# A change to a kernel

A Trainium2 kernel in raw Bass for eight cores. Each change is traced through the code before it is run; then its result is given, and at the end why.

## The inputs

From the reference program:

~~~python
kernel_name = 'mk_xattn_ffn_d4_seqx_r8_328d9b'
~~~

The reference program's inputs, by name, type and shape, before any split over the cores:

~~~text
x: float32 [32, 64, 128]
ctx_1024: float32 [32, 64, 128]
mask_BxS2_if0: int32 [32, 64]
L0_xattn_Wq: float32 [128, 128]
L0_xattn_bq: float32 [128]
L0_xattn_Wk: float32 [128, 128]
L0_xattn_bk: float32 [128]
L0_xattn_Wv: float32 [128, 128]
L0_xattn_bv: float32 [128]
L0_xattn_Wo: float32 [128, 128]
L0_xattn_bo: float32 [128]
L0_ffn_U1: float32 [128, 32]
L0_ffn_V1: float32 [32, 512]
L0_ffn_b1: float32 [512]
L0_ffn_U2: float32 [512, 32]
L0_ffn_V2: float32 [32, 128]
L0_ffn_b2: float32 [128]
L1_xattn_W_ih: float32 [512, 256]
L1_xattn_W_hh: float32 [512, 128]
L1_xattn_b_ih: float32 [512]
L1_xattn_b_hh: float32 [512]
L1_xattn_Wq: float32 [128, 128]
L1_xattn_Wout: float32 [128, 256]
L1_xattn_b_out: float32 [128]
L1_ffn_up: float32 [8, 256, 128]
L1_ffn_gate: float32 [8, 256, 128]
L1_ffn_down: float32 [8, 128, 256]
L1_ffn_router: float32 [8, 128]
L1_ffn_w_up_s: float32 [256, 128]
L1_ffn_w_gate_s: float32 [256, 128]
L1_ffn_w_down_s: float32 [128, 256]
L2_xattn_igate_kernel: float32 [384, 4]
L2_xattn_igate_bias: float32 [4]
L2_xattn_fgate_kernel: float32 [384, 4]
L2_xattn_fgate_bias: float32 [4]
L2_xattn_outnorm_scale: float32 [128]
L2_ffn_w1: float32 [512, 128]
L2_ffn_conv_w: float32 [512, 1, 3]
L2_ffn_conv_b: float32 [512]
L2_ffn_w2: float32 [128, 512]
L3_xattn_Wk: float32 [128, 128]
L3_xattn_bk: float32 [128]
L3_xattn_Wv: float32 [128, 128]
L3_xattn_bv: float32 [128]
L3_xattn_Wq: float32 [128, 128]
L3_xattn_bq: float32 [128]
L3_xattn_Woff: float32 [80, 128]
L3_xattn_boff: float32 [80]
L3_xattn_Wo: float32 [128, 128]
L3_xattn_bo: float32 [128]
L3_ffn_Wr: float32 [128, 8]
L3_ffn_rb: float32 [8]
L3_ffn_W1: float32 [8, 128, 256]
L3_ffn_W2: float32 [8, 256, 128]
L3_ffn_W3: float32 [8, 128, 256]
L3_ffn_Ws1: float32 [128, 256]
L3_ffn_Ws2: float32 [256, 128]
L3_ffn_Ws3: float32 [128, 256]
~~~

## The kernel

This version passes the check below. Parts that the changes do not touch are left out, as marked.

~~~python
import itertools
import math
import numpy as np
import concourse.bass as bass
import concourse.mybir as mybir
from concourse.bass_utils import run_bass_kernel_spmd
from contextlib import ExitStack
F32 = mybir.dt.float32
BF16 = mybir.dt.bfloat16
I32 = mybir.dt.int32
ALU = mybir.AluOpType
ACT = mybir.ActivationFunctionType
# ... lines 13 to 64 left out
def build(nc, w, mask, out):
    ctx = ExitStack()
    with ctx:
# ... lines 68 to 71 left out
        ps = ctx.enter_context(nc.psum_tensor("ps", [128, 8, 512], F32))
        v, loaded = {}, {}
        tiles = {}
        for pack, parts in PACKS.items():
            tiles[pack] = sb("pack_" + pack, [128, sum(c for _, _, c in parts)])
# ... lines 77 to 113 left out
        LNB = 3
        ln_q, ln_r = sb("ln_q", [128, TOK]), sb("ln_r", [128, TOK])
        ln_centred, ln_squared, ln_var, ln_std, ln_done = [sem("ln_" + s) for s in ("centred", "squared", "var", "std", "done")]
        def ln_index(c, which):
            if (c, which) == (0, 4):
                return 12
            if (c, which) == (1, 0):
                return 11
            return 7 + 5 * c + which
        def ln_tensor(pe, h, n, src, cols, centre="centre", mean="mean", alone=False):
            nc.tensor.matmul(ps[:, LNB, 0:cols], v[centre], src, start=True, stop=True).then_inc(ln_centred, 1)
# ... lines 125 to 127 left out
            nc.tensor.matmul(ps[:, LNB, 256:256 + cols], v[mean], ln_q[:, 0:cols], start=True, stop=True).wait_op(ln_squared, n + 1, GE).then_inc(ln_var, 1)
# ... lines 129 to 132 left out
        ln_log, ln_logs = sem("ln_log"), itertools.count(1)
        table_of = sb("table_of", [128, 16])
        tables = itertools.count()
# ... lines 136 to 138 left out
        def ln_scalar(act, h, n, cols, eps, early=False):
# ... lines 140 to 142 left out
            nc.scalar.activation(ln_q[:, 0:cols], ps[:, LNB, 0:cols], ACT.Square).wait_op(ln_centred, n + 1, GE).then_inc(ln_squared, 1)
            yield h + 1
            r = ln_r[:, 0:cols]
            nc.scalar.activation(r, ps[:, LNB, 256:256 + cols], ACT.Ln, bias=eps[:, :]).wait_op(ln_var, n + 1, GE).then_inc(ln_log, 1)
            nc.scalar.activation(r, r, ACT.Exp, scale=-0.5).wait_op(ln_log, next(ln_logs), GE).then_inc(ln_std, 1)
        def ln_vector(dve, n, cols, dst):
            shape = list(dst.shape)
            c, r = ps[:, LNB, 0:cols], ln_r[:, 0:cols]
            if len(shape) == 3:
                c, r = [a.rearrange("p (a b) -> p a b", a=shape[1]) for a in (c, r)]
            nc.vector.tensor_tensor(dst, c, r, ALU.mult).wait_op(ln_std, n + 1, GE).then_inc(ln_done, 1)
# ... lines 154 to 157 left out
        def lnc_index(n):
            return n - 3 if n < ln_index(0, 4) else 8
        def lnc_bank(n):
            return LNB if n < ln_index(0, 4) else 0
# ... lines 162 to 182 left out
        def lnc_vector(dve, u, n, cols, dst, eps, groups=1):
# ... lines 184 to 192 left out
            nc.vector.tensor_tensor(dst, c, r, ALU.mult).wait_op(lnc_copied, lnc_index(n) + 1, GE).then_inc(ln_done, 1)
# ... lines 194 to 207 left out
        def drain(work):
            for _ in work:
# ... lines 210 to 228 left out
        a1_q8, a1_k8, a1_v8t = [early(GRP, R * 4) for _ in range(3)]
# ... lines 230 to 263 left out
        def a1_scores(pe, h):
            if h == 0:
                pe.wait_ge(a1_proj_copied, 2)
            else:
                pe.wait_ge(a1_rest_copied, A1_NEXT if h == 1 else A1_NEXT + A1_LAST)
                pe.wait_ge(ln_done, 3 if h == 1 else 5)
# ... lines 270 to 390 left out
        def f2_tensor(pe, u, part):
# ... lines 392 to 395 left out
            nc.tensor.matmul(ps[0:RANK, 7, 0:n].rearrange("p (b t) -> p b t", b=B), v["u1"], xn_bt[:, :, t0:t1], start=True,
                             stop=True).wait_op(ln_done, 2 * part + 2, GE).then_inc(f2_p_ready, 1)
# ... lines 398 to 482 left out
        def early_norm(part, which):
            at = EARLY["ln", part, which]
            return {0: at, "v": EARLY["var", part, which], 1: EARLY["done", part, which]}
        def first_tensor(pe):
# ... lines 487 to 497 left out
            for which in (1, 2):
                pe.wait_ge(x_done, done(0, which))
                yield from ln_tensor(pe, 0, which, x_bt[:, :, t0:t1], B * (t1 - t0))
                if which == 1:
# ... lines 502 to 529 left out
        def early_tensor(pe):
            u = EARLY
            for part in (1, 2):
# ... lines 533 to 546 left out
                for which in (1, 2):
                    yield u["ln", part, which]
                    pe.wait_ge(x_done, done(part, which))
                    yield from lnc_tensor(pe, early_norm(part, which), 2 * part + which, x_bt[:, :, t0:t1], B * (t1 - t0))
                    if which == 1:
# ... lines 552 to 608 left out
        l_fill16 = sb("l_fill16", [128, 384], BF16)
# ... lines 610 to 624 left out
        (l_setup, l_scaled, l_pre_ready, l_pre_copied, l_gates_ready, l_tanh_ready, l_uv_ready, l_cell_ready, l_ct_ready, l_tc_ready, l_h_ready, l_scored, l_hp_ready,
         l_max_ready, l_exp_ready, l_pt_ready, l_sum_ready, l_rcp_ready, l_ctx_ready, l_y_ready, l_attn_ready, l_ch_ready, l_zeroed) = [sem("l_" + s) for s in (
             "setup", "scaled", "pre_ready", "pre_copied", "gates_ready", "tanh_ready", "uv_ready", "cell_ready", "ct_ready", "tc_ready", "h_ready", "scored", "hp_ready",
             "max_ready", "exp_ready", "pt_ready", "sum_ready", "rcp_ready", "ctx_ready", "y_ready", "attn_ready", "ch_ready", "zeroed")]
        l_o_ready = sem("l_o_ready")
        w_x, w_a, w_h = [v[k].rearrange("p (j n) -> p j n", j=4) for k in ("w_x", "w_a", "w_h")]
        L_SETUP, L_SCALED = 8, 6
        L_TOTAL, FILL, FILL_BEFORE, FILL_AFTER = 72, 384, 4, 3
        def l_gpsimd(pool):
            for t, value in ((l_bias16, 0.0), (l_ones16, 0.0), (l_zero16, 0.0), (l_hm, 0.0), (l_tt, 0.0)):
                full = t[:, :, :] if len(t.shape) == 3 else t[:, :]
                nc.gpsimd.memset(full, value).then_inc(l_setup, 1)
            nc.gpsimd.memset(l_fill16[:, :], 0.0).then_inc(l_setup, 1)
            have(pool, "lstm")
            nc.gpsimd.tensor_copy(l_rowmask[:, :], v["rowmask"]).then_inc(l_setup, 1)
            nc.gpsimd.tensor_copy(l_colmask[:, :], v["colmask"]).then_inc(l_setup, 1)
            gate_of = lambda t, g: t[:, :, 32 * g:32 * g + 32]
            for ap, by in ((gate_of(w_x, 2), 2.0), (gate_of(w_a, 2), 2.0), (w_h[:, :, 0:64], 0.5), (gate_of(w_h, 3), 0.5), (v["wout_h"], 0.5)):
                nc.gpsimd.tensor_scalar(ap, ap, by, None, ALU.mult).then_inc(l_scaled, 1)
            pstep(pool, nc.gpsimd.tensor_tensor(l_bias[:, :], v["b_ih"], v["b_hh"], ALU.add))
            g = l_bias[:, :].rearrange("p (j n) -> p j n", j=4)[:, :, 64:96]
            pstep(pool, nc.gpsimd.tensor_scalar(g, g, 2.0, None, ALU.mult))
            pool.wait_ge(l_setup, L_SETUP)
            for k in range(3):
                row = slice(32 * k, 32 * k + 1)
                pstep(pool, nc.gpsimd.tensor_copy(l_part[:, :], l_bias[:, :]))
                pstep(pool, nc.gpsimd.tensor_copy(l_bias16[row, :], l_part[row, :]))
                ins = nc.gpsimd.memset(l_ones16[row, :], 1.0)
                pstep(pool, ins)
                if k < 2:
                    pstep(pool, nc.gpsimd.tensor_copy(l_rest[:, :], l_part[:, :]))
                    pstep(pool, nc.gpsimd.tensor_tensor(l_bias[:, :], l_bias[:, :], l_rest[:, :], ALU.subtract))
            nc.gpsimd.engine_nop().then_inc(l_scaled, 1)
        def l_pre_tensor(pe):
            have(pe, "lstm")
            nc.tensor.matmul(ps[:, SC, 0:TOK], v["l_wq"], cT, start=True, stop=True).then_inc(l_pre_ready, 1)
            for k in range(2):
                for b in range(B):
                    keys = cT[:, T * b + 32 * k:T * b + 32 * k + 32]
                    mm = nc.tensor.matmul(ps[32 * b:32 * b + 32, GATES[1], cut(k, 128)], keys, v["wout_c"], start=True, stop=True)
            mm.then_inc(l_pre_ready, 1)
        def l_clear_tensor(pe):
            pe.wait_ge(a1_rest_copied, A1_NEXT)
            pe.wait_ge(l_zeroed, 1)
            pe.wait_ge(l_setup, L_SETUP)
            for bank in GATES:
                nc.tensor.matmul(ps[:, bank, 0:288], l_zero16[:, 0:128], l_zero16[:, :], start=True, stop=True)
            nc.tensor.matmul(ps[:, SC, L_TOTAL:L_TOTAL + 1], v["mean"], l_pone[:, :], start=True, stop=True)
        l_pone = sb("l_pone", [128, 1])
        def l_pre_vector(dve):
            nc.vector.memset(l_pone[:, :], 1.0).then_inc(l_zeroed, 1)
            nc.vector.tensor_scalar(l_cq[:, :], ps[:, SC, 0:TOK], 0.5, None, ALU.mult).wait_op(l_pre_ready, 1, GE).then_inc(l_pre_copied, 1)
            nc.vector.tensor_tensor(l_cw[:, :, :], ps[:, GATES[1], 0:256].rearrange("p (a b) -> p a b", a=2), spread(v["b_out"], 1, 2), ALU.add).wait_op(l_pre_ready, 2, GE).then_inc(l_pre_copied, 1)
        score = ps[:, SC, 0:T + 1]
        hpart = [ps[:, bank, 128:256] for bank in GATES]
        ctxt = [ps[:, bank, 256:288] for bank in GATES]
        total = ps[:, SC, L_TOTAL:L_TOTAL + 1]
        def gates_of(t):
            return ps[:, GATES[t % 2], 0:128]
        def l_gates_x(t):
            g = gates_of(t)
            for j in range(4):
                nc.tensor.matmul(g[32 * j:32 * j + B], xn[:, t:TOK:T], w_x[:, j, :], start=True, stop=False)
            for j in range(4):
                mm = nc.tensor.matmul(g[32 * j:32 * j + B], l_ones16[:, :], l_bias16[:, cut(j, 128)], start=False, stop=t == 0)
            return mm
# ... lines 691 to 696 stand in the diff
                for j in range(4):
                    mm = nc.tensor.matmul(g[32 * j:32 * j + B], l_attn[:, t - 1, 0:B], w_a[:, j, :], start=False, stop=True)
                    if j == 0:
                        mm.wait_op(l_attn_ready, t, GE)
                mm.then_inc(l_gates_ready, 1)
            if t + 1 < T:
                l_gates_x(t + 1)
            l_fill(SHORT.get(3 * t, 0) if pending(3 * t) else FILL_BEFORE)
            for j in range(4):
                nc.tensor.matmul(score[32 * j:32 * j + 32], l_rowmask[:, cut(j, 32)], l_colmask[:, :], start=True, stop=False)
            meanwhile(3 * t)
            for j in range(B):
                mm = nc.tensor.matmul(score[32 * j:32 * j + B, 0:T], l_hm[:, cut(j, B)], l_cq[:, cut(j, T)], start=False, stop=True)
                if j == 0:
                    mm.wait_op(l_h_ready, t + 1, GE)
            mm.then_inc(l_scored, 1)
            for b in range(B):
                mm = nc.tensor.matmul(hpart[t % 2][32 * b:32 * b + 32], l_h[:, b:b + 1].broadcast_to([128, 32]), v["wout_h"], start=True, stop=True)
            mm.then_inc(l_hp_ready, 1)
            if t + 1 < T:
                g = gates_of(t + 1)
                for j in range(4):
                    nc.tensor.matmul(g[32 * j:32 * j + B], l_h, w_h[:, j, :], start=False, stop=False)
            meanwhile(3 * t + 1)
            for j in range(4):
                mm = nc.tensor.matmul(total[32 * j:32 * j + B], v["rowsel"], l_sum[:, :], start=True, stop=True)
                if j == 0:
                    mm.wait_op(l_exp_ready, t + 1, GE)
            mm.then_inc(l_sum_ready, 1)
            pe.wait_ge(l_ch_ready, t + 1)
            for k in range(2):
                for j in range(4):
                    mm = nc.tensor.matmul(ctxt[t % 2][32 * j:32 * j + B], l_pt[:, 32 * k:32 * k + B], l_ch[:, k, cut(j, 32)], start=k == 0, stop=k == 1)
                    if k == j == 0:
                        mm.wait_op(l_pt_ready, t + 1, GE)
            mm.then_inc(l_ctx_ready, 1)
            if pending(3 * t + 2):
                meanwhile(3 * t + 2)
                if 3 * t + 2 in SHORT:
                    pe.wait_ge(l_rcp_ready, t + 1)
                    l_fill(SHORT[3 * t + 2])
            else:
                pe.wait_ge(l_rcp_ready, t + 1)
                l_fill(FILL_AFTER)
        def l_step_vector(dve, t, meanwhile):
            nc.vector.scalar_tensor_tensor(l_uv[:, :, :], l_tt[:, 0:2, :], 1.0, l_tt[:, 2:5:2, :], ALU.add, ALU.mult).wait_op(l_tanh_ready, t + 1, GE).then_inc(l_uv_ready, 1)
            nc.vector.scalar_tensor_tensor(l_tt[:, 4, :], l_uv[:, 1, :], 0.5, l_uv[:, 0, :], ALU.mult, ALU.add).wait_op(l_uv_ready, t + 1, GE).then_inc(l_cell_ready, 1)
            nc.vector.transpose(l_ct[:, :], l_tt[:, 4, :]).wait_op(l_cell_ready, t + 1, GE).then_inc(l_ct_ready, 1)
            begin(nc.vector.transpose(l_ot[:, :], l_tt[:, 3, :]).wait_op(l_o_ready, t + 1, GE))
            dve.wait_ge(v_step, counts["v"])
            nc.vector.scalar_tensor_tensor(l_h, l_ot[:, 0:B], 1.0, l_tc[:, :], ALU.add, ALU.mult).wait_op(l_tc_ready, t + 1, GE).then_inc(l_h_ready, 1)
            meanwhile(3 * t)
            nc.vector.tensor_reduce(l_nmax[:, :], score, AX.X, ALU.max, negate=True).wait_op(l_scored, t + 1, GE).then_inc(l_max_ready, 1)
            nc.vector.tensor_tensor(l_ch[:, :, :], l_cw[:, :, :], spread(hpart[t % 2], 1, 2), ALU.add).wait_op(l_hp_ready, t + 1, GE).then_inc(l_ch_ready, 1)
            nc.vector.transpose(l_pt[:, :], l_p[:, 0:T]).wait_op(l_exp_ready, t + 1, GE).then_inc(l_pt_ready, 1)
            nc.vector.reciprocal(l_rcp[:, :], total).wait_op(l_sum_ready, t + 1, GE).then_inc(l_rcp_ready, 1)
            meanwhile(3 * t + 1)
            nc.vector.transpose(l_attn[:, t, :], l_y[:, :]).wait_op(l_y_ready, t + 1, GE).then_inc(l_attn_ready, 1)
            meanwhile(3 * t + 2)
        def l_step_scalar(act, t, meanwhile):
            nc.scalar.activation(l_tt[:, 0:3, :].rearrange("p a b -> p (a b)"), gates_of(t)[:, 0:96], ACT.Tanh, scale=0.5).wait_op(l_gates_ready, t + 1, GE).then_inc(l_tanh_ready, 1)
            nc.scalar.activation(l_tt[:, 3, :], gates_of(t)[:, 96:128], ACT.Tanh, scale=0.5).then_inc(l_o_ready, 1)
            nc.scalar.activation(l_tc[:, :], l_ct[:, 0:B], ACT.Tanh, scale=0.5).wait_op(l_ct_ready, t + 1, GE).then_inc(l_tc_ready, 1)
            meanwhile(3 * t)
            nc.scalar.activation(l_p[:, :], score, ACT.Exp, bias=l_nmax[:, :], accum_out=l_sum[:, :]).wait_op(l_max_ready, t + 1, GE).then_inc(l_exp_ready, 1)
            meanwhile(3 * t + 1)
# ... lines 763 to 780 left out
        LN_MIX8 = ln_index(2, 0)
# ... lines 782 to 799 left out
        def mx_tensor(pe, h, c):
# ... lines 801 to 804 left out
            nln = ln_index(c, 0)
            pe.wait_ge(ln_done, nln + 1)
            for i in range(tiles_):
                mm = nc.tensor.matmul(ps[0:size, LNB, cut(i, E)], mx_xn[:, cut(i, size)], v["router1"], start=True, stop=True)
# ... lines 809 to 813 left out
            def turn():
                pe.wait_ge(mx_weights, n + 1)
                for i in range(tiles_):
                    mm = nc.tensor.matmul(ps[0:E, LNB, 64 + size * i:64 + size * i + size], mx_wtok[0:size, i, 0:E], mx_ident[0:size, 0:size],
                                          start=True, stop=True)
                mm.then_inc(mx_turned, 1)
            def spread_weight(e):
# ... lines 821 to 824 left out
                nc.tensor.matmul(ps[:, LNB, 0:cols], mx_pick[1][:, e, :], mx_wrow[0:E, 0:cols],
# ... lines 826 to 864 left out
        def mx_vector(dve, h, c, route):
# ... lines 866 to 868 left out
            nln = ln_index(c, 0)
            dve.wait_ge(ln_done, nln + 1)
            def weigh(i):
# ... lines 872 to 876 left out
                else:
                    nc.vector.scalar_tensor_tensor(mx_xw[i % 2][:, 0:cols], ps[:, LNB, 0:cols], 0.5, mx_xn[:, 0:cols],
# ... lines 879 to 891 left out
            yield from route(h, dve, ps[0:size, LNB, 0:tiles_ * E].rearrange("p (j e) -> p j e", e=E), tiles_, size, n)
# ... lines 893 to 896 left out
            nc.vector.tensor_copy(mx_wrow[0:E, 0:cols], ps[0:E, LNB, 64:64 + cols]).then_inc(mx_wrow_ready, 1)
# ... lines 898 to 919 left out
        LAST_UP, LAST_SPREAD, LAST_N = (UP_BANK, 0), (LNB, 1), 2
# ... lines 921 to 924 left out
        def m8_tensor(pe):
# ... lines 926 to 928 left out
            pe.wait_ge(ln_done, LN_MIX8 + 1)
            for i in range(PAIRS):
                mm = nc.tensor.matmul(ps[:, LNB, cut(i, E)], mx_xn[:, cut(i, NB)], v["router2"], start=True, stop=True)
# ... lines 932 to 969 left out
            for i in range(PAIRS):
                mm = nc.tensor.matmul(ps[0:rows, LNB, 64 + NB * i:64 + NB * i + NB], mx_wtok[:, i, :], mx_ident[:, :], start=True, stop=True)
# ... lines 972 to 983 left out
        def m8_vector(dve):
            n, cols, rows = 9 * LAST_N, TOK, PICK_PARTS * E
            have(dve, "moe2")
            dve.wait_ge(ln_done, LN_MIX8 + 1)
# ... lines 988 to 1007 left out
            for stage in m8_route(0, dve, ps[:, LNB, 0:PAIRS * E].rearrange("p (j e) -> p j e", e=E), PAIRS, NB, LAST_N):
# ... lines 1009 to 1012 left out
            nc.vector.tensor_copy(mx_wrow[0:rows, 0:cols], ps[0:rows, LNB, 64:64 + cols]).then_inc(mx_wrow_ready, 1)
# ... lines 1014 to 1032 left out
        def ms_tensor(pe, u):
            tiles_, size, _ = mx_sizes(0)
# ... lines 1035 to 1037 left out
            pe.wait_ge(ln_done, ln_index(0, 0) + 1)
            for i in range(tiles_):
                mm = nc.tensor.matmul(ps[0:size, LNB, cut(i, E)], mx_xn[:, cut(i, size)], v["router1"], start=True, stop=True)
# ... lines 1041 to 1059 left out
            def spread_weight(e):
# ... lines 1061 to 1064 left out
                nc.tensor.matmul(ps[:, LNB, 0:cols], mx_pick[1][:, e, :], mx_wrow[0:E, 0:cols], start=True, stop=True).then_inc(mx_spread, 1)
# ... lines 1066 to 1075 left out
            for i in range(tiles_):
                mm = nc.tensor.matmul(ps[0:E, LNB, 64 + size * i:64 + size * i + size], mx_wtok[0:size, i, 0:E], mx_ident[0:size, 0:size], start=True, stop=True)
# ... lines 1078 to 1097 left out
        def ms_vector(dve, u):
            tiles_, size, _ = mx_sizes(0)
            cols = tiles_ * size
            have(dve, "moe1")
            def weigh(i):
                if i >= 2:
                    dve.wait_ge(mx_up_ready, i - 1)
                nc.vector.scalar_tensor_tensor(mx_xw[i % 2][:, 0:cols], ps[:, LNB, 0:cols], 0.5, mx_xn[:, 0:cols], ALU.mult, ALU.mult).wait_op(mx_spread, i, GE).then_inc(mx_xw_ready, 1)
# ... lines 1106 to 1116 left out
            dve.wait_ge(ln_done, ln_index(0, 0) + 1)
            begin(nc.vector.tensor_copy(logits, ps[0:size, LNB, 0:tiles_ * E].rearrange("p (j e) -> p j e", e=E)).wait_op(mx_routed, 1, GE))
# ... lines 1119 to 1126 left out
            nc.vector.tensor_copy(mx_wrow[0:E, 0:cols], ps[0:E, LNB, 64:64 + cols]).wait_op(mx_turned, 1, GE).then_inc(mx_wrow_ready, 1)
# ... lines 1128 to 1142 left out
        def ms_scalar(act, u):
            cols = B * (RANGE_A[0][1] - RANGE_A[0][0])
            yield u["first"]
            nc.scalar.activation(mx_xw[0][:, 0:cols], mx_xn[:, 0:cols], ACT.Copy, scale=0.5).wait_op(ln_done, ln_index(0, 0) + 1, GE).then_inc(mx_xw_ready, 1)
# ... lines 1147 to 1164 left out
        def m8_route(h, dve, logits, tiles_, size, n):
# ... lines 1166 to 1174 left out
            for k, which in enumerate((m_hot1, m_hot2)):
                step(nc.vector.tensor_tensor(here(m_r), here(which), here(m_logits), ALU.mult))
# ... lines 1177 to 1205 left out
        (l5_set, l5_gates, l5_gcopied, l5_abs, l5_logf_ready, l5_run, l5_gf, l5_rows, l5_nm_ready, l5_qk, l5_mb, l5_fmb, l5_log, l5_d, l5_c, l5_sums, l5_en_ready,
# ... lines 1207 to 1221 left out
            pe.wait_ge(l5_set, L5_SET)
            for i in range(PAIRS):
                mm = nc.tensor.matmul(ps[:, 5, cut(i, 2 * NH)], cT[:, cut(i, KEYS)], gw[:, 1, :], start=True, stop=True)
            mm.then_inc(l5_pre, 1)
        def l5_pre_vector(dve):
            have(dve, "mid")
            src = ps[:, 5, 0:PAIRS * 2 * NH].rearrange("p (i n) -> p i n", i=PAIRS)
            begin(nc.vector.tensor_tensor(l5_gpre[:, :, :], src, spread(v["gb"], 1, PAIRS), ALU.add).wait_op(l5_pre, 1, GE))
        SERIES = [2.0 / (2 * k + 1) for k in range(8)]
        l5_z, l5_z2 = [sb("l5_" + k, [128, PAIRS * NH]) for k in ("z", "z2")]
        l5_q = sb("l5_q", [128, 4, PAIRS * NH])
        l5_even, l5_odd = sb("l5_even", [128, 4]), sb("l5_odd", [128, 4])
        l5_z_ready = sem("l5_z_ready")
        l5_squared = sem("l5_squared")
        def l5_log_gpsimd(pool):
            for k in range(4):
                nc.gpsimd.memset(l5_even[:, k:k + 1], SERIES[2 * k]).then_inc(l5_squared, 1)
                nc.gpsimd.memset(l5_odd[:, k:k + 1], SERIES[2 * k + 1]).then_inc(l5_squared, 1)
            n = PAIRS * NH
            z, z2 = l5_z[:, :], l5_z2[:, :]
            pool.wait_ge(l5_squared, 8)
            pool.wait_ge(l5_z_ready, 1)
            pstep(pool, nc.gpsimd.tensor_tensor(z2, z, z, ALU.mult))
            q = l5_q[:, :, :]
            pstep(pool, nc.gpsimd.tensor_tensor(q, spread(l5_odd[:, :], 2, n), spread(z2, 1, 4), ALU.mult))
            nc.gpsimd.tensor_tensor(z2, z2, z2, ALU.mult).then_inc(l5_squared, 1)
            pstep(pool, nc.gpsimd.tensor_tensor(q, q, spread(l5_even[:, :], 2, n), ALU.add))
            pool.wait_ge(l5_squared, 9)
            odd, even = l5_q[:, 1:4:2, :], l5_q[:, 0:4:2, :]
            pstep(pool, nc.gpsimd.tensor_tensor(odd, odd, spread(z2, 1, 2), ALU.mult))
            nc.gpsimd.tensor_tensor(z2, z2, z2, ALU.mult).then_inc(l5_squared, 1)
            pstep(pool, nc.gpsimd.tensor_tensor(even, even, odd, ALU.add))
            pool.wait_ge(l5_squared, 10)
            low, high = l5_q[:, 0, :], l5_q[:, 2, :]
            pstep(pool, nc.gpsimd.tensor_tensor(high, high, z2, ALU.mult))
            least = l5_z2[:, :].rearrange("p (a b) -> p a b", a=PAIRS)
            nc.gpsimd.tensor_scalar(least, l5_gate[:, :, NH:2 * NH], 0.0, None, ALU.min).then_inc(l5_squared, 1)
            pstep(pool, nc.gpsimd.tensor_tensor(low, low, high, ALU.add))
            pstep(pool, nc.gpsimd.tensor_tensor(low, low, z, ALU.mult))
            pool.wait_ge(l5_squared, 11)
            nc.gpsimd.tensor_tensor(l5_logf[:, :, :], least, low.rearrange("p (a b) -> p a b", a=PAIRS), ALU.subtract).then_inc(l5_logf_ready, 1)
        SCORES = ((1, 1, 2, 2, 2, 0, 0), (2, 1, 0, 0, 0, 1, 4))
        def l5_tensor(pe, u, c):
            a0, a1 = RANGE_A[c]
            nq = 2 * (a1 - a0)
            pe.wait_ge(ln_done, ln_index(c, 1) + 1)
            for i in range(PAIRS):
                mm = nc.tensor.matmul(ps[:, 7, cut(i, 2 * NH)], l5_xn[:, cut(i, KEYS)], gw[:, 0, :], start=True, stop=True)
            mm.then_inc(l5_gates, 1)
            heads = iter([(i, h) for i in range(PAIRS) for h in range(NH)])
            def scores(stage):
                for i, h in (next(heads) for _ in range(SCORES[c][stage])):
                    q = l5_xn_bt[:, 2 * i:2 * i + 2, a0:a1]
                    mm = nc.tensor.matmul(ps[:, 4 + i, cut(h, nq)].rearrange("p (b t) -> p b t", b=2), l5_k[:, i, h, :], q, start=True, stop=True)
                    if h == NH - 1:
                        mm.then_inc(l5_qk, 1)
            scores(0)
            yield u["abs"]
            scores(1)
            yield u["series"]
            scores(2)
            yield u["more"]
            scores(3)
            yield u["still"]
            scores(4)
            yield u["run"]
# ... lines 1288 to 1293 stand in the diff
                    mm = nc.tensor.transpose(ps[0:NH, LNB, TOK * k + KEYS * i:TOK * k + KEYS * i + KEYS], src[:, i, :], ident)
            mm.then_inc(l5_rows, 1)
            scores(6)
            nm_bt = l5_nm[:, :].rearrange("p (b t) -> p b t", b=B)
            fm_bt = l5_fm[:, :].rearrange("p (b t) -> p b t", b=B)
            for i in range(PAIRS):
                for h in range(NH):
                    yield u["pick", NH * i + h]
                    if i == h == 0:
                        pe.wait_ge(l5_nm_ready, c + 1)
                    mm = nc.tensor.matmul(ps[:, 6 + i, cut(h, nq)].rearrange("p (b t) -> p b t", b=2), v["pick128"][:, cut(h, 128)], nm_bt[:, 2 * i:2 * i + 2, a0:a1],
                                          start=True, stop=True)
                mm.then_inc(l5_mb, 1)
            yield u["pick", PAIRS * NH]
            nc.tensor.matmul(ps[:, LNB, 0:PAIRS * nq].rearrange("p (b t) -> p b t", b=B), v["pick32"], fm_bt[:, :, a0:a1], start=True, stop=True).then_inc(l5_fmb, 1)
            for i in range(PAIRS):
                yield u["sums", i]
                pe.wait_ge(l5_c, 2 * c + i + 1)
                for k in range(2):
                    for h in range(NH):
# ... lines 1314 to 1319 stand in the diff
            cols = PAIRS * nq
            gate = l5_gate
            yield u["gates"]
            nc.vector.tensor_tensor(gate[:, :, :], ps[:, 7, 0:PAIRS * 2 * NH].rearrange("p (a b) -> p a b", a=PAIRS), l5_gpre[:, :, :],
                                    ALU.add).wait_op(l5_gates, c + 1, GE).then_inc(l5_gcopied, 1)
            yield u["series"]
            fa, z, z2 = l5_fa[:, :, :], *[t[:, :].rearrange("p (a b) -> p a b", a=PAIRS) for t in (l5_z, l5_z2)]
            if c == 0:
                begin(nc.vector.tensor_scalar(z2, fa, 2.0, None, ALU.add).wait_op(l5_abs, 2, GE))
                step(nc.vector.reciprocal(z2, z2))
                end(nc.vector.tensor_tensor(z, fa, z2, ALU.mult)).then_inc(l5_z_ready, 1)
            else:
                nc.vector.scalar_tensor_tensor(l5_logf[:, :, :], gate[:, :, NH:2 * NH], 0.0, fa, ALU.min, ALU.subtract).wait_op(l5_abs, 2 + 3, GE).then_inc(l5_logf_ready, 1)
            yield u["run"]
            run = ps[:, 7, 64:64 + PAIRS * NH].rearrange("p (a b) -> p a b", a=PAIRS)
            nc.vector.tensor_tensor(l5_g[:, :, :], gate[:, :, 0:NH], run, ALU.subtract).wait_op(l5_run, c + 1, GE).then_inc(l5_gf, 1)
            nc.vector.tensor_copy(l5_f[:, :, :], run).then_inc(l5_gf, 1)
            yield u["scan"]
            begin(nc.vector.tensor_tensor_scan(l5_nm[:, :], v["reset"], ps[0:NH, LNB, 0:TOK], -BIG, ALU.add, ALU.max).wait_op(l5_rows, c + 1, GE))
            yield u["fm"]
            end(nc.vector.tensor_tensor(l5_fm[:, :], ps[0:NH, LNB, TOK:2 * TOK], l5_nm[:, :], ALU.add)).then_inc(l5_nm_ready, 1)
            causal = v["causal"].rearrange("p (b t) -> p b t", b=2)[:, :, a0:a1]
            for i in range(PAIRS):
                e = l5_e[i][:, :, 0:nq]
                yield u["bias", i]
                begin(nc.vector.tensor_tensor(e, ps[:, 6 + i, 0:NH * nq].rearrange("p (h s) -> p h s", h=NH), spread(l5_g[:, i, :], 2, nq), ALU.add).wait_op(l5_mb, 2 * c + i + 1, GE))
                yield u["causal", i]
                end(nc.vector.tensor_tensor(e.rearrange("p h (b t) -> p h b t", b=2), e.rearrange("p h (b t) -> p h b t", b=2), spread(causal, 1, NH), ALU.min)).then_inc(l5_log, 1)
            for i in range(PAIRS):
                e = l5_e[i][:, :, 0:nq]
                yield u["c", i]
                dve.wait_ge(l5_d, 2 * c + i + 1)
                nc.vector.scalar_tensor_tensor(e, ps[:, 4 + i, 0:NH * nq].rearrange("p (h s) -> p h s", h=NH), DH ** -0.5, e, ALU.mult, ALU.mult).wait_op(l5_qk, 2 * c + i + 1, GE).then_inc(l5_c, 1)
            yield u["n"]
            dve.wait_ge(l5_en_ready, c + 1)
            dve.wait_ge(l5_abs_ready, c + 1)
            n = l5_n[:, 0:cols]
            begin(nc.vector.tensor_tensor(n, n, l5_en[:, 0:cols], ALU.max))
            step(nc.vector.tensor_scalar(n, n, 1e-6, None, ALU.add))
            first, second = l5_n[:, 0:cols // 2], l5_n[:, cols // 2:cols]
            yield u["inverse", 0]
            step(nc.vector.reciprocal(first, first))
            yield u["inverse", 1]
            step(nc.vector.reciprocal(second, second))
            yield u["h"]
            end(nc.vector.tensor_tensor(l5_h[:, 0:cols], ps[:, 6, 0:cols], n, ALU.mult)).then_inc(l5_h_ready, 1)
        def l5_scalar(act, u, c):
            a0, a1 = RANGE_A[c]
            nq = 2 * (a1 - a0)
            cols = PAIRS * nq
            f = l5_gate[:, :, NH:2 * NH]
            fa = l5_fa[:, :, :]
            yield u["abs"]
            nc.scalar.activation(fa, f, ACT.Abs).wait_op(l5_gcopied, c + 1, GE).then_inc(l5_abs, 1)
            nc.scalar.activation(fa, fa, ACT.Exp, scale=-1.0).wait_op(l5_abs, 2 * c + 1, GE).then_inc(l5_abs, 1)
            if c == 1:
                nc.scalar.activation(fa, fa, ACT.Ln, bias=1.0).wait_op(l5_abs, 2 + 2, GE).then_inc(l5_abs, 1)
            for i in range(PAIRS):
                e = l5_e[i][:, :, 0:nq]
                yield u["exp", i]
                nc.scalar.activation(e, e, ACT.Exp).wait_op(l5_log, 2 * c + i + 1, GE).then_inc(l5_d, 1)
                if i == 0:
                    yield u["en"]
                    nc.scalar.activation(l5_en[:, 0:cols], ps[:, LNB, 0:cols], ACT.Exp, scale=-1.0).wait_op(l5_fmb, c + 1, GE).then_inc(l5_en_ready, 1)
            yield u["absn"]
            nc.scalar.activation(l5_n[:, 0:cols], ps[:, 6, 256:256 + cols], ACT.Abs).wait_op(l5_sums, 2 * c + 2, GE).then_inc(l5_abs_ready, 1)
        hn = sb("hn", [128, PAIRS * QA])
        def l5_add_vector(dve, c):
            a0, a1 = RANGE_A[c]
            xs = x_bt[:, :, a0:a1]
            nc.vector.scalar_tensor_tensor(xs, hn[:, 0:B * (a1 - a0)].rearrange("p (b t) -> p b t", b=B), v["scale"], xs, ALU.mult, ALU.add).wait_op(ln_done, ln_index(c, 2) + 1, GE).then_inc(x_done, 1)
# ... lines 1391 to 1442 left out
        def b6_tensor(pe, u, c):
# ... lines 1444 to 1446 left out
            pe.wait_ge(ln_done, ln_index(c, 3) + 1)
# ... lines 1448 to 1554 left out
        SPREAD_BANKS, LEAD = ((D7_MISC,), (D7_MISC, LNB, 4, 5)), (1, 3)
# ... lines 1556 to 1561 left out
        def d7_pre_tensor(pe, which, half):
            bank, weight = (4, "k_w") if which == 0 else (A1_LAST_BANK, "v_w")
# ... lines 1564 to 1568 left out
        def d7_pre_vector(dve, which):
            bank, dst, bias, ready = ((4, d7_kr, "k_b", d7_kr_ready), (A1_LAST_BANK, d7_vr, "v_b", d7_vr_ready))[which]
            nc.vector.tensor_tensor(dst[:, :, :], ps[:, bank, :].rearrange("p (b d) -> p b d", b=B), spread(v[bias], 1, B), ALU.add).wait_op(d7_kv, which + 1, GE).then_inc(ready, 1)
# ... lines 1572 to 1599 left out
        def d7_tensor(pe, h, c):
# ... lines 1601 to 1604 left out
            nc.tensor.matmul(ps[:, D7_MISC, 0:NB], v["q_w"], d7_xn[:, :], start=True, stop=True).wait_op(ln_done, ln_index(c, 4) + 1, GE)
# ... lines 1606 to 1747 left out
            return r0, r1, B * (r1 - r0)
        SAMPLED, NORM8, ROUTE8 = 0, 0, 2
        def units_beside():
            u, last = {}, BESIDE - 1
            def put(stage, *groups):
                nonlocal last
                u[stage], last = placed(last, *groups)
            norm = (1, (0,)), (2, ("v",)), (2, (1,))
            put("norm4", *norm)
            items = [(third, ((name, i),)) for i in range(1, len(ITEMS)) for third, name in ((0, "gate"), (1, "product"), (2, "up"))]
            put("mix4", (0, ("first",)), (1, ("best", "hot")), (2, ("up0",)), *items, (0, ("last", "add")))
            put("norm5", *norm)
            put("lstm5", (0, ("gates",)), (1, ("abs",)), (2, ("series",)), (0, ("more",)), (2, ("still",)), (0, ("run",)), (2, ("rows", "scan")), (0, ("fm",)),
                (2, [("pick", 0), ("pick", 1), ("pick", 2)]), (0, [("pick", 3), ("pick", 4), ("pick", 5), ("bias", 0)]), (1, [("causal", 0)]),
                (2, [("pick", 6), ("pick", 7), ("bias", 1), ("exp", 0)]), (0, [("pick", 8), ("causal", 1)]), (1, [("c", 0), ("exp", 1)]), (2, ["en", ("c", 1)]),
                (0, [("sums", 0), ("sums", 1)]), (1, ("absn", "n")), (2, [("inverse", 0), ("inverse", 1)]), (0, ("h",)))
            put("heads5", *norm)
            put("norm6", (0, (0,)), (1, ("v",)), (1, (1,)))
            put("ffn6", (2, ("first",)), (0, [("x", "max")]), (1, [("x", "scale"), ("x", ("round", 0))]), (2, [("x", ("worth", 0)), ("x", ("round", 1))]), (0, [("x", ("worth", 1))]),
                (1, ("turn",)), (2, [("up", 0), ("up", 1)]), (0, [("up", 2), ("up", 3), ("copy", 0), ("copy", 1)]), (1, [("copy", 2), ("copy", 3)]),
                (2, [("mid", 0), ("mid", 1)]), (0, [("mid", 2), ("mid", 3), ("conv", 0)]), (1, [("conv", 1)]), (2, [("conv", 2), ("conv", 3)]), (0, [("conv", 4)]), (1, [("conv", 5)]),
                (2, [("conv", 6), ("conv", 7)]), (0, ("tanh",)), (1, ("silu",)), (2, [("h", 0), ("h", 1)]), (0, [("h", 2), ("h", 3)]), (1, [("hidden", "max")]),
                (2, [("hidden", "scale")]), (0, [("hidden", ("round", 0))]), (1, [("hidden", ("worth", 0))]), (2, [("hq", 0), ("hq", 1), ("hq", 2), ("hq", 3), "hqt"]),
                (0, [("out", 0), ("out", 1), ("out", 2), ("out", 3), "add"]))
            put("norm7", *norm)
            return u
        def units_alone():
            u, first = {}, 1
            def put(stage, count, *groups):
                nonlocal first
                u[stage] = {name: first + n for n, names in enumerate(groups) for name in names}
                u[stage]["at"] = first
                first += count
            put("norm4", 2)
            put("mix4", len(ITEMS) + 3)
            put("norm5", 2)
            put("lstm5", 8, ("gates",), ("abs", "series", "more", "still"), ("run",), ("rows", "scan", "fm"), [("pick", n) for n in range(4)] + [("bias", 0), ("causal", 0)],
                [("pick", n) for n in range(4, 9)] + [("bias", 1), ("causal", 1), ("exp", 0), "en", ("c", 0)], [("exp", 1), ("c", 1), ("sums", 0)], [("sums", 1), "absn", "n", ("inverse", 0), ("inverse", 1), "h"])
            put("heads5", 2)
            put("norm6", 2)
            put("ffn6", 9, ["first"] + [("x", k) for k in ("max", "scale", ("round", 0), ("worth", 0), ("round", 1), ("worth", 1))], ("turn",),
                [("up", k) for k in range(FB)] + [("copy", k) for k in range(FB)], [("mid", k) for k in range(FB)] + [("conv", k) for k in range(4)], [("conv", k) for k in range(4, 8)],
                ("tanh", "silu"), [("h", k) for k in range(FB)] + [("hidden", k) for k in ("max", "scale", ("round", 0), ("worth", 0))], [("hq", k) for k in range(FB)] + ["hqt"],
                [("out", k) for k in range(FB)] + ["add"])
            put("norm7", 2)
            return u
        BESIDE = 3 * RANGE_A[0][1]
        UNITS = units_beside(), units_alone()
        SHORT = {}
        for part in (1, 2):
            SHORT[EARLY["p", part]] = SHORT[EARLY["out", 2]] = 2
            for which in (1, 2):
                SHORT[EARLY["var", part, which]] = SHORT[EARLY["done", part, which]] = 1
        for stage in ("norm4", "norm5", "heads5", "norm7"):
            SHORT[UNITS[0][stage]["v"]] = SHORT[UNITS[0][stage][1]] = 1
        def later_tensor(pe, c):
            a0, a1, na = width(c, False)
            r0, r1, _ = width(c, True)
            u = UNITS[c]
            def norm(stage, which, src, cols, *weights):
                yield u[stage][0] if c == 0 else u[stage]["at"]
                if which == 2:
                    pe.wait_ge(l5_h_ready, c + 1)
                else:
                    pe.wait_ge(x_done, done(c, (3, 4, None, 5, 6)[which]))
                if c == 0:
                    yield from lnc_tensor(pe, u[stage], ln_index(c, which), src, cols, *weights, groups=NH if which == 2 else 1)
                else:
                    yield from ln_tensor(pe, u[stage]["at"], ln_index(c, which), src, cols, *weights, alone=which == 4)
            yield from norm("norm4", 0, x_bt[:, :, a0:a1], na)
            if c == 0:
                yield u["mix4"]["first"]
                yield from ms_tensor(pe, u["mix4"])
            else:
                yield u["mix4"]["at"]
                yield from mx_tensor(pe, u["mix4"]["at"], c)
            yield from norm("norm5", 1, x_bt[:, :, a0:a1], na)
            yield u["lstm5"]["gates"]
            yield from l5_tensor(pe, u["lstm5"], c)
# ... lines 1827 to 1832 stand in the diff
            a0, a1, na = width(c, False)
            u = UNITS[c]
            def norm(stage, which, cols, dst):
                if c == 0:
                    yield from lnc_vector(dve, u[stage], ln_index(c, which), cols, dst, HEAD_EPS if which == 2 else LN_EPS, groups=NH if which == 2 else 1)
                else:
                    yield u[stage]["at"] + 1
                    ln_vector(dve, ln_index(c, which), cols, dst)
            yield BESIDE if c == 0 else 0
            dve.wait_ge(l_attn_ready, a1)
            xs = x_bt[:, :, a0:a1]
            nc.vector.tensor_tensor(xs, xs, l_attn[:, a0:a1, 0:B].rearrange("p t b -> p b t"), ALU.add).then_inc(x_done, 1)
            yield from norm("norm4", 0, na, mx_xn[:, 0:na])
            if c == 0:
                yield u["mix4"]["first"]
                yield from ms_vector(dve, u["mix4"])
            else:
                yield from mx_vector(dve, u["mix4"]["at"], c, m4_route)
            yield from norm("norm5", 1, na, l5_xn_bt[:, :, a0:a1])
            yield from l5_vector(dve, u["lstm5"], c)
            yield from norm("heads5", 2, na, hn[:, 0:na])
            l5_add_vector(dve, c)
            yield from norm("norm6", 3, na, b6_xn[:, 0:na])
            yield from b6_vector(dve, u["ffn6"], c)
            yield from norm("norm7", 4, NB, d7_xn[:, :])
        def later_scalar(act, c):
            _, _, na = width(c, False)
            u = UNITS[c]
            def norm(stage, which, cols, eps):
                if c == 0:
                    return lnc_scalar(act, u[stage], ln_index(c, which), cols)
                return ln_scalar(act, u[stage]["at"], ln_index(c, which), cols, eps, early=which < 4)
            if c == 1:
                table(ACT.Ln)
            yield from norm("norm4", 0, na, eps_ln)
            if c == 0:
                yield from ms_scalar(act, u["mix4"])
            else:
                yield from mx_scalar(act, u["mix4"]["at"], c)
                table(ACT.Ln)
            yield from norm("norm5", 1, na, eps_ln)
            yield from l5_scalar(act, u["lstm5"], c)
            yield from norm("heads5", 2, na, eps_head)
            yield from norm("norm6", 3, na, eps_ln)
            if c == 1:
                table(ACT.Tanh)
            yield from b6_scalar(act, u["ffn6"], c)
            yield from norm("norm7", 4, NB, eps_ln)
        def later_gpsimd(pool):
            na, nb = B * (RANGE_A[0][1] - RANGE_A[0][0]), NB
            lnc_gpsimd(pool, ln_index(0, 0), na)
            d7_setup_gpsimd(pool)
            lnc_gpsimd(pool, ln_index(0, 1), na)
            l5_log_gpsimd(pool)
            lnc_gpsimd(pool, ln_index(0, 2), na, NH)
            lnc_gpsimd(pool, ln_index(0, 3), na)
            lnc_gpsimd(pool, ln_index(0, 4), nb)
        def sampled_tensor(pe, c):
            yield SAMPLED
            yield from d7_tensor(pe, SAMPLED, c)
        def last_tensor(pe):
            yield NORM8
            pe.wait_ge(x_done, done(1, 6))
            pe.wait_ge(d7_added, 2)
            yield from ln_tensor(pe, NORM8, LN_MIX8, x, TOK, alone=True)
            m8_tensor(pe)
# ... lines 1899 to 1905 left out
        def prepare_tensor(pe):
# ... lines 1907 to 1909 left out
            for at, which, half in ((93, 0, 0), (96, 0, 1), (99, 1, 0), (102, 1, 1)):
                yield at
                d7_pre_tensor(pe, which, half)
# ... lines 1913 to 1947 left out
        def side_by_side(*works):
            heads = [(slots, work, next(work, None)) for work, slots in works]
            while any(unit is not None for _, _, unit in heads):
                k = min((n for n in range(len(heads)) if heads[n][2] is not None), key=lambda n: heads[n][0](heads[n][2]))
                slots, work, _ = heads[k]
# ... lines 1953 to 1975 left out
        def _(sp):
# ... lines 1977 to 1992 left out
        def _(pool):
# ... lines 1994 to 2008 left out
        def _(pe):
# ... lines 2010 to 2013 left out
            pe.wait_ge(ln_done, 1)
# ... lines 2015 to 2018 left out
            pe.wait_ge(ln_done, 3)
            l_gates_x(0).then_inc(l_gates_ready, 1)
            rest, meanwhile, pending = in_thirds(merged(early_tensor(pe), project_tensor(pe), prepare_tensor(pe), later_tensor(pe, 0)))
            for t in range(T):
                for part in (1, 2):
                    if t + 1 == RANGE_0[part][0]:
                        pe.wait_ge(ln_done, 2 * part + 3)
# ... lines 2026 to 2030 left out
        def _(dve):
# ... lines 2032 to 2038 left out
            rest, meanwhile, _ = in_thirds(merged(early_vector(dve), project_vector(dve), prepare_vector(dve), later_vector(dve, 0)))
# ... lines 2040 to 2045 left out
        def _(act):
# ... lines 2047 to 2049 left out
            rest, meanwhile, _ = in_thirds(early_scalar(act), later_scalar(act, 0))
# ... lines 2051 to 2055 left out
def constants():
# ... lines 2057 to 2063 left out
    colmask = np.zeros((2, T + 1), np.float32)
    colmask[0, :T], colmask[1, T] = -BIG, -BIG
    rowsel = np.zeros((128, B), np.float32)
    for j in range(B):
        rowsel[32 * j + j, j] = 1
    reset = np.zeros((NH, TOK), np.float32)
# ... lines 2070 to 2083 left out
def laid_out(a):
# ... lines 2085 to 2087 left out
    for k in "qkv":
        wide = np.zeros((128, R, 32), np.float32)
        wide[:, :, :DR] = a["L0_xattn_W" + k].T.reshape(128, R, DR)
        o["w" + k] = wide.reshape(128, -1)
        tall = np.zeros((B, 32, R), np.float32)
        tall[:, :DR] = a["L0_xattn_b" + k].reshape(R, DR).T
        o["b" + k] = tall.reshape(128, R)
    wo = np.zeros((4, 32, 4, 128), np.float32)
# ... lines 2096 to 2135 left out
def pack(parts, values):
    whole = np.zeros((128, sum(c for _, _, c in parts)), np.float32)
# ... lines 2138 to 2142 left out
def build_program():
    nc = bass.Bass("TRN2", target_bir_lowering=False)
    w = {n: nc.dram_tensor("in_" + n, (128, sum(c for _, _, c in parts)), F32, kind="ExternalInput").ap() for n, parts in PACKS.items()}
# ... lines 2146 to 2154 left out
    for core in range(NCORES):
# ... lines 2156 to 2167 left out
~~~

## The check

Each version is built for the chip and then run in the instruction-level simulator with its race detector on. The run must end, and the outputs must be finite and agree with the reference within bounds. A version can fail by a data race, a semaphore race, a deadlock, NaN or inf, wrong values, a read of memory that it has not written, or a refusal by the build. The simulator fills memory that was never written with NaN and refuses most reads of bytes that still belong to an earlier tile.

## Change 1, to the kernel above

~~~diff
--- before.py
+++ after.py
@@ -691,6 +691,9 @@
         def l_fill(count):
             for _ in range(count):
                 nc.tensor.matmul(ps[:, SC, 128:128 + FILL], l_fill16[:, 0:128], l_fill16[:, 0:FILL], start=True, stop=True)
+        def zeros(count, c0, c1):
+            for _ in range(count):
+                nc.tensor.matmul(ps[:, LNB, c0:c1], l_fill16[:, 0:128], l_fill16[:, 0:c1 - c0], start=True, stop=True)
         def l_step_tensor(pe, t, meanwhile, pending):
             if t > 0:
                 g = gates_of(t)
@@ -1288,6 +1291,8 @@
             nc.tensor.matmul(ps[:, 7, 64:64 + PAIRS * NH], v["tri"], l5_logf[:, :, :].rearrange("p a b -> p (a b)"), start=True, stop=True).wait_op(l5_logf_ready, c + 1, GE).then_inc(l5_run, 1)
             scores(5)
             yield u["rows"]
+            if c == 1:
+                zeros(3, 0, 384)
             pe.wait_ge(l5_gf, 2 * c + 2)
             for k, src in enumerate((l5_g, l5_f)):
                 for i in range(PAIRS):
@@ -1314,6 +1319,9 @@
                         left = v["ctok"][:, D * i + DH * h:D * i + DH * h + DH] if k == 0 else l5_ones[:, :]
                         mm = nc.tensor.matmul(ps[DH * h:DH * h + DH, 6, 256 * k + nq * i:256 * k + nq * i + nq], left, l5_e[i][:, h, 0:nq], start=True, stop=True)
                 mm.then_inc(l5_sums, 1)
+            if c == 1:
+                pe.wait_ge(l5_en_ready, 2)
+                zeros(6, 128, 512)
         def l5_vector(dve, u, c):
             a0, a1 = RANGE_A[c]
             nq = 2 * (a1 - a0)
@@ -1827,6 +1835,9 @@
             yield from norm("heads5", 2, l5_h[:, 0:na], na, "headcentre", "headmean")
             yield from norm("norm6", 3, x_bt[:, :, a0:a1], na)
             yield u["ffn6"]["first"]
+            if c == 1:
+                pe.wait_ge(ln_done, ln_index(1, 3) + 1)
+                zeros(8, 0, 384)
             yield from b6_tensor(pe, u["ffn6"], c)
             yield from norm("norm7", 4, x_bt[:, :, r0:r1], NB)
         def later_vector(dve, c):
~~~

### Trace

1. Hunk by hunk.
   - Hunk 1 adds `zeros(count, c0, c1)`: matmuls of `l_fill16` into `ps[:, LNB, c0:c1]`, LNB = 3, start and stop set, no semaphore.
   - Hunk 2: for c == 1 in `l5_tensor`, `zeros(3, 0, 384)` before the wait `l5_gf` >= 4.
   - Hunk 3: for c == 1, after both sums, a wait `l5_en_ready` >= 2, then `zeros(6, 128, 512)`.
   - Hunk 4: for c == 1, before `b6_tensor`, a wait on `ln_done`, then `zeros(8, 0, 384)`.

2. Are the operands legal and written? `l_fill16` is [128, 384] BF16. The moving slices are 0:384, 0:384 (512 - 128) and 0:384. The stationary slice is 128 columns. The output is 384 fp32 columns, 1536 bytes, ending at column 512 at most, so it stays within one 2 KiB bank. The Pool memset of `l_fill16` is one of 5 + 1 + 2 = 8 `l_setup` increments. `pe.wait_ge(l_setup, L_SETUP)` in `l_clear_tensor` precedes the recurrence, and c = 1 work uses the same tensor later. Both operands are BF16 slices of `l_fill16`, which that memset sets to 0.0, so the products are exact zeros.

3. Does hunk 2 overwrite bank 3 while norm5 of part 1 still reads it? `ln_index(1, 1)` = 7 + 5 + 1 = 13, and `l5_tensor` opens with `pe.wait_ge(ln_done, 14)`. That increment comes from `ln_vector`, whose multiply reads `ps[:, LNB, 0:cols]` and waits for `ln_std`. `ln_std` comes after the Ln read of columns 256 onward, and the Square read precedes `ln_var`. All three readers are finished by then.

4. What is read from bank 3 after the three matmuls? The transposes write `ps[0:NH, LNB, ...]` for k = 0, 1 and i = 0, 1, covering columns 0 to 2*TOK. The scan reads only after `l5_rows` >= 2. The Trainium skill's TensorEngine page says matmuls start and complete in program order, so the zeros land before the transposes and before that increment. Nothing accumulates across them: every printed bank 3 matmul is start and stop, so clearing written-bits costs nothing.

5. Hunk 3: which readers of bank 3 are open after the sums? The candidates are the scan, the `l5_fm` add over TOK:2*TOK, and ACT's Exp of `ps[:, LNB, 0:cols]`. The first two precede `l5_nm_ready`, which PE waits at the first pick (c + 1 = 2). The Exp increments `l5_en_ready`: once for c = 0, once for c = 1. A value of 2 therefore means the second read is over. The columns 128:512 may overlap 0:cols, and the bank is the same in any case; the new wait covers both.

6. Can that wait hang? At i = 1 PE already waits `l5_c` >= 4, which needs `l5_d` >= 4, the Exp of i = 1. In `l5_scalar` the "en" activation is emitted between the two Exps, and ACT's queue is strict FIFO. Its producer, the `l5_fmb` matmul, is issued before the sums. The wait is nearly satisfied on arrival.

7. After hunk 3, "heads5" calls `ln_tensor` on bank 3. Its centre matmul follows the zeros on PE, and ACT reads only after `ln_centred`. DVE's "h" and ACT's "absn" read bank 6, not bank 3. No reader is exposed.

8. Hunk 4: `ln_index(1, 3)` = 15, wait for 16. Index 11 is (1, 0), 12 is (0, 4), 13 to 15 are (1, 1) to (1, 3), so the sixteenth increment is norm6's own multiply. This closes ACT's and DVE's reads of bank 3. Deadlock? `later_tensor` has emitted all of norm6's matmuls before this point. DVE's norm6 multiply sits at slot at + 1, and "first" is at + 2. `b6_tensor` prints the same wait, so the new one only comes somewhat earlier. The next printed use of bank 3 in this stream is norm7, again start and stop.

9. Could the sampled attention of part 0, placed beside part 1, hold data in bank 3? `SPREAD_BANKS` gives part 0 only `(D7_MISC,)`; LNB appears for part 1 alone, after norm7. `lnc_bank` sends index 12 to bank 0. The value of `D7_MISC` and the merging lines are left out; norm5, heads5 and norm6 of part 1 already write all partitions of bank 3 in the same stretch.

10. Weighing: no fault was found. The riskiest access is `zeros(6, 128, 512)` against ACT's Exp read of bank 3, closed by `pe.wait_ge(l5_en_ready, 2)`. The remaining risk lies in an unseen bank 3 user beside part 1. The forecast is a pass, with unchanged values.

Verdict before the run: it passes the check (chance of passing: 92 in 100).

### Result

The version passed the check.

## Why change 1 passed

A near version failed with a data race:

~~~text
PsumBankConflict: PSUM bank conflict (core 0): Activation READ(ps) and the earlier PE WRITE(ps) both use PSUM bank 3, partitions 0-31, and nothing orders them: the earlier instruction is PE instruction #3879 and engine Activation is only synchronized with PE instructions through #3877.
Prior Instruction I-4548 :  PE Matmult out=[dt.float32@ps_set+1664:[[4096, 128], [1, 384]]] in=[dt.bfloat16@l_fill16_set:[[384, 128], [1, 384]], dt.bfloat16@l_fill16_set:[[384, 128], [1, 128]]] start_tensor_calc=True stop_tensor_calc=True tile_size=(128, 128) tile_position=(0, 0) 
[cut]
~~~

From that version to this one:

~~~diff
--- before.py
+++ after.py
@@ -1314,6 +1314,4 @@
             for i in range(PAIRS):
                 yield u["sums", i]
-                if c == 1:
-                    zeros(2, 128, 512)
                 pe.wait_ge(l5_c, 2 * c + i + 1)
                 for k in range(2):
@@ -1323,5 +1321,6 @@
                 mm.then_inc(l5_sums, 1)
             if c == 1:
-                zeros(5, 128, 512)
+                pe.wait_ge(l5_en_ready, 2)
+                zeros(6, 128, 512)
         def l5_vector(dve, u, c):
             a0, a1 = RANGE_A[c]
@@ -1824,6 +1823,4 @@
                 else:
                     yield from ln_tensor(pe, u[stage]["at"], ln_index(c, which), src, cols, *weights, alone=which == 4)
-                    if which in (2, 3):
-                        zeros(6, 384, 512)
             yield from norm("norm4", 0, x_bt[:, :, a0:a1], na)
             if c == 0:
~~~

The weak place is the gap between the `l5_fmb` matmul, which fills bank 3, and ACT's `l5_en` Exp of `ps[:, LNB, 0:cols]`. PE must not write bank 3 there. The passing version issues its zeros only after both sums and after `pe.wait_ge(l5_en_ready, 2)`, the increment of that Exp for c = 1.

The near version put `zeros(2, 128, 512)` before `pe.wait_ge(l5_c, ...)`. The message's write starts at 1664 = 3 * 512 + 128 and spans 384 columns, so it is a `zeros(..., 128, 512)` and not the 384:512 one. The reader is likely the `l5_en` Exp, racing a zero from the i = 0 trip: Activation is ordered only through PE #3877, and the write is #3879. Even `l5_c` >= 3 would need only the first Exp of `l5_e`, which ACT runs before `l5_en`.

The second sum's wait, `l5_c` >= 4, needs `l5_d` = 4, which ACT gives after `l5_en`. So the final zeros were already ordered through that chain, and the new wait states it directly. Moving the early zeros out is what removes this race. The rule, no two engines in one bank and quadrant unordered, is in the message and the Trainium skill's PSUM page.

The trace in hindsight. The forecast was right. Steps 5 and 6 decided it: they name the `l5_en` Exp as the open reader, the wait that covers it, and ACT's order between the two Exps. Step 4 overstates: "every printed bank 3 matmul is start and stop". The `spread_weight` matmul in `mx_tensor` is printed without its flags, which are left out; `l5_tensor`'s own bank 3 writes do not depend on it. Step 9 rested on left-out lines, the value of `D7_MISC` and the merging of streams. The pass settles its doubt about another user of bank 3 beside part 1 in the simulator; on a chip, not run.

To carry over. When filler matmuls are added to a PSUM bank, list each other engine's read or write of that bank still open at that point, whatever its columns, and find what on PE, such as a wait, implies that the access has completed.
